# A change to a kernel

A Trainium2 kernel in raw Bass. Each change is traced through the code before it is run; then its result is given, and at the end why.

## The inputs

The reference program's inputs, by name, type and shape:

~~~text
x: float32 [32, 128, 128]
cond_1024: float32 [32, 128]
L0_cond_W_z: float32 [128, 128]
L0_cond_U_z: float32 [128, 128]
L0_cond_C_z: float32 [128, 128]
L0_cond_b_z: float32 [128]
L0_cond_W_r: float32 [128, 128]
L0_cond_U_r: float32 [128, 128]
L0_cond_C_r: float32 [128, 128]
L0_cond_b_r: float32 [128]
L0_cond_W: float32 [128, 128]
L0_cond_U: float32 [128, 128]
L0_cond_C: float32 [128, 128]
L0_cond_b: float32 [128]
L0_attn_W_in: float32 [128, 648]
L0_attn_conv_w: float32 [384, 16]
L0_attn_conv_b: float32 [384]
L0_attn_dt_bias: float32 [8]
L0_attn_A_log: float32 [8]
L0_attn_D: float32 [8]
L0_attn_init_states: float32 [8, 32, 64]
L0_attn_norm_w: float32 [256]
L0_attn_W_out: float32 [256, 128]
L0_attn_W_nl: float32 [128, 128]
L0_attn_b_nl: float32 [128]
L0_cond2_WQ_w: float32 [128, 1024]
L0_cond2_WQ_b: float32 [1024]
L0_cond2_WK_w: float32 [128, 1024]
L0_cond2_WK_b: float32 [1024]
L0_cond2_WV_w: float32 [128, 1024]
L0_cond2_WV_b: float32 [1024]
L0_cond2_WO_w: float32 [1024, 128]
L0_cond2_WO_b: float32 [128]
L0_ffn_router_kernel_DE: float32 [128, 8]
L0_ffn_kernel_gating_EDF: float32 [8, 128, 256]
L0_ffn_kernel_up_EDF: float32 [8, 128, 256]
L0_ffn_kernel_down_EFD: float32 [8, 256, 128]
L1_cond_Wx: float32 [128, 512]
L1_cond_Wh: float32 [128, 512]
L1_cond_b: float32 [512]
L1_attn_wq: float32 [128, 128]
L1_attn_bq: float32 [128]
L1_attn_wk: float32 [128, 128]
L1_attn_bk: float32 [128]
L1_attn_wv: float32 [128, 128]
L1_attn_bv: float32 [128]
L1_attn_wo: float32 [128, 128]
L1_attn_bo: float32 [128]
L1_attn_rel_bias: float32 [32, 16]
L1_cond2_Wx: float32 [128, 512]
L1_cond2_Wh: float32 [128, 512]
L1_cond2_b: float32 [512]
L1_ffn_sw1: float32 [128, 256]
L1_ffn_sw2: float32 [128, 256]
L1_ffn_sw3: float32 [256, 128]
L1_ffn_ew1: float32 [8, 128, 256]
L1_ffn_ew2: float32 [8, 128, 256]
L1_ffn_ew3: float32 [8, 256, 128]
L1_ffn_rw: float32 [128, 8]
L1_ffn_rb: float32 [8]
~~~

## The kernel

This version passes the check below. Parts that the changes do not touch are left out, as marked.

~~~python
import concourse.bass as bass
from concourse import mybir
from contextlib import ExitStack
F32 = mybir.dt.float32
F32R = mybir.dt.float32r
BF16 = mybir.dt.bfloat16
ALU = mybir.AluOpType
ACT = mybir.ActivationFunctionType
AX = mybir.AxisListType
class Tok:
    def __init__(self, sem, step):
        self.sem, self.step, self.used, self.value = sem, step, False, None
class Counter:
    def __init__(self, prog, name):
        self.h = prog.ctx.enter_context(prog.nc.semaphore(name))
        self.count = 0
class Prog:
    ENG = ("tensor", "scalar", "vector", "gpsimd", "sync")
    def __init__(self, nc, ctx):
        self.nc, self.ctx = nc, ctx
        self.q = {e: [] for e in self.ENG}
    def sb(self, name, shape, dt=F32):
        return self.ctx.enter_context(self.nc.sbuf_tensor(name, shape, dt))
    def bank(self, name):
        return self.ctx.enter_context(self.nc.psum_tensor(name, [128, 512], F32))
    def counter(self, name):
        return Counter(self, name)
    def put(self, eng, counter, fn, waits, step=1):
        tok = Tok(counter, step)
        flat = []
        def take(w):
            if isinstance(w, (list, tuple)):
                for x in w:
                    take(x)
            elif w is not None:
                w.used = True
                flat.append(w)
# ... lines 38 to 42 left out
    def emit(self):
# ... lines 44 to 49 left out
        for e in self.ENG:
            def body(eng, e=e):
                seen = {}
                for fn, waits, tok in self.q[e]:
# ... lines 54 to 62 left out
                    if tok.used:
                        ins.then_inc(tok.sem.h, tok.step)
            blocks = {"tensor": block.tensor, "scalar": block.scalar, "vector": block.vector,
                            "gpsimd": block.gpsimd, "sync": block.sync}
            blocks[e](body)
class Stage:
    def __init__(self, p, name):
        self.p, self.name, self.c, self.latest = p, name, {}, {}
    def put(self, eng, fn, waits):
        if eng not in self.c:
            self.c[eng] = self.p.counter(f"s_{self.name}_{eng}")
        t = self.latest[eng] = self.p.put(eng, self.c[eng], fn, waits)
        return t
    def end(self):
        return list(self.latest.values())
    def mm(self, out, lhsT, rhs, start, stop, *waits):
        return self.put("tensor", lambda e: e.matmul(out, lhsT, rhs, start=start, stop=stop, skip_group_check=True), waits)
    def tr(self, out, in_, ident, *waits):
        return self.put("tensor", lambda e: e.transpose(out, in_, ident), waits)
    def act(self, out, in_, func, *waits, bias=0.0, scale=1.0):
        return self.put("scalar", lambda e: e.activation(out, in_, func, bias=bias, scale=scale), waits)
    def actsum(self, out, in_, func, total, *waits):
        return self.put("scalar", lambda e: e.activation(out, in_, func, accum_out=total), waits)
    def tt(self, out, a, b, op, *waits, eng="vector"):
        return self.put(eng, lambda e: e.tensor_tensor(out, a, b, op), waits)
    def ts(self, out, a, s1, s2, op0, op1, *waits, eng="vector"):
        if op1 is None:
            return self.put(eng, lambda e: e.tensor_scalar(out, a, s1, None, op0), waits)
        return self.put(eng, lambda e: e.tensor_scalar(out, a, s1, s2, op0, op1), waits)
    def stt(self, out, a, s, b, op0, op1, *waits):
        return self.put("vector", lambda e: e.scalar_tensor_tensor(out=out, in0=a, scalar=s, in1=b, op0=op0, op1=op1), waits)
    def cp(self, out, a, *waits, eng="vector"):
        return self.put(eng, lambda e: e.tensor_copy(out, a), waits)
    def red(self, out, a, op, *waits):
        return self.put("vector", lambda e: e.tensor_reduce(out, a, axis=AX.X, op=op), waits)
    def recip(self, out, a, *waits):
        return self.put("vector", lambda e: e.reciprocal(out, a), waits)
    def memset(self, out, v, *waits, eng="gpsimd"):
        return self.put(eng, lambda e: e.memset(out, v), waits)
    def sel(self, out, in_, op, fill, base, pattern, cm, *waits):
        return self.put("gpsimd", lambda e: e.affine_select(out=out, in_=in_, compare_op=op, fill=fill, base=base,
                                                            pattern=pattern, channel_multiplier=cm), waits)
def run(*lanes):
    lanes = [list(x) if isinstance(x, tuple) else [x, 1] for x in lanes]
    while lanes:
        for l in list(lanes):
            for _ in range(l[1]):
                try:
                    next(l[0])
                except StopIteration:
                    lanes.remove(l)
                    break
NB, T, D = 32, 128, 128
N = NB * T
def bc(ap, axis, n):
    a = ap.unsqueeze(axis)
    shape = list(a.shape)
    shape[axis] = n
    return a.broadcast_to(shape)
def program(nc, I, out, only=None, dbg=None):
    ctx = ExitStack()
    with ctx:
        p = Prog(nc, ctx)
        K = Kernel(p, I, out)
        K.consts()
        if only is None:
            K.all()
        else:
            K.one(only, dbg)
        p.emit()
class Kernel:
    def __init__(self, p, I, out):
        self.p, self.I, self.out = p, I, out
        sb = p.sb
        self.X = sb("X", [128, NB, T])
        self.G = sb("G", [128, NB, T])
        self.bank = [p.bank(f"B{i}") for i in range(8)]
        self.tX = None
        self.tG = None
        self.ndma = 0
        self.open = []
        self.moefree = None
        self.cattfree = None
        self.wr = None
        self.cout = p.counter('s_out')
        self.tGfree = None
        self.work = sb("work", [128, 74 * 256])
        self.catt = sb("catt", [128, 36 * 256])
        self.wfree = []
        self.NT = 6
        self.CY = 4
        self.LD = 2
        self.VC = (1, 4, 7)
        self.R1 = 8
        self.R2 = 4
        self.R3 = 14
        self.R4 = 1
        self.R5 = 1
        self.WY = 2
        self.lag2 = 1
    def area(self, base, shape, dt=F32):
        n = 1
        for s in shape[1:]:
            n *= s
        words = n if dt == F32 else (n + 1) // 2
        t, at = base
        assert at + words <= t.shape[1], (at, words, t.shape)
        base[1] = at + words
        v = t[0:shape[0], at:at + words]
        if dt != F32:
            v = v.bitcast(dt)
        if len(shape) == 3:
            v = v.rearrange("p (a b) -> p a b", b=shape[2])
        elif len(shape) == 4:
            v = v.rearrange("p (a b c) -> p a b c", b=shape[2], c=shape[3])
        return v
    def load(self, dst, src, *waits, eng="sync", counter=None):
        if counter is None:
            self.ndma += 1
            counter = self.p.counter(f"s_ld{self.ndma}")
        return self.p.put(eng, counter, lambda e: e.dma_start(dst, src), waits, 16)
    def loads(self, pairs, *waits, eng="sync"):
        self.ndma += 1
        c = self.p.counter(f"s_ld{self.ndma}")
        for d, s in pairs:
            t = self.load(d, s, *waits, eng=eng, counter=c)
        return t
    def consts(self):
        p, I = self.p, self.I
        S = self.S0 = Stage(p, "const")
        sb = p.sb
        self.ident = sb("ident", [128, 128])
        self.identb = sb("identb", [128, 128], BF16)
        t = S.memset(self.ident[:], 0.0)
        self.tI = S.sel(self.ident[:], self.ident[:], ALU.not_equal, 1.0, 0, [[-1, 128]], 1, t)
        self.tIb = S.cp(self.identb[:], self.ident[:], self.tI, eng="gpsimd")
        self.tri = sb("tri", [128, 128])
        self.triq = sb("triq", [128, 128])
        self.low = sb("low", [128, 128])
        self.ones = sb("ones", [128, 128])
        t1 = S.memset(self.ones[:], 1.0)
        t = S.sel(self.tri[:], self.ones[:], ALU.is_ge, 0.0, 0, [[1, 128]], -1, t1)
        t2 = S.sel(self.low[:], self.ones[:], ALU.is_gt, 0.0, 0, [[-1, 128]], 1, t1)
        t3 = S.ts(self.triq[:], self.tri[:], 0.25, None, ALU.mult, None, t, eng="gpsimd")
        self.tTri = t3
        self.cond = sb("condt", [32, 128])
        self.condT = sb("condT", [128, 32])
        self.condT2 = sb("condT2", [128, 32])
        tl = self.load(self.cond[:], I["cond_1024"])
        B = self.bank[0]
        t = S.tr(B[:, 0:32], self.cond[:], self.ident[0:32, 0:32], tl, self.tI)
        self.tcond = S.act(self.condT[:], B[:, 0:32], ACT.Copy, t)
        self.tcond2 = S.act(self.condT2[:], B[:, 0:32], ACT.Copy, t, scale=2.0)
        self.tcond = self.tcond2
        self.gw = sb("gw", [128, 9, 128])
        self.gb = sb("gb", [128, 3])
        ws = ["L0_cond_W_z", "L0_cond_W_r", "L0_cond_W", "L0_cond_U_z", "L0_cond_U_r", "L0_cond_U",
              "L0_cond_C_z", "L0_cond_C_r", "L0_cond_C"]
        self.lgw = self.loads([(self.gw[:, i, :], I[n]) for i, n in enumerate(ws)] +
                              [(self.gb[:, i:i + 1], I[n].rearrange("(p o) -> p o", o=1))
                               for i, n in enumerate(["L0_cond_b_z", "L0_cond_b_r", "L0_cond_b"])])
    def load_x(self):
        S, I = self.S0, self.I
        w = [self.work, 0]
        xt = self.area(w, [128, NB, D])
        tok = []
        for u in range(4):
            tok.append(self.load(xt[:, u * 8:u * 8 + 8, :], I["x"][u * 8:u * 8 + 8].rearrange("b t d -> t b d"),
                                 eng="sync" if u % 2 else "scalar"))
        cur = {}
        for u in range(8):
            B = self.bank[2 + u % 4]
            for j in range(4):
                t = S.tr(B[:, j * 128:(j + 1) * 128], xt[:, 4 * u + j, :], self.ident[:], tok[u // 2], self.tI, cur.get(u % 4))
            dst = self.X[:, 4 * u:4 * u + 4, :].rearrange("p b t -> p (b t)")
            if u % 2:
                cur[u % 4] = S.cp(dst, B[:], t)
            else:
                cur[u % 4] = S.act(dst, B[:], ACT.Copy, t)
        self.tX = list(cur.values())
        self.wfree = self.tX
    def gru(self, banks=(6, 7), zbanks=(4, 5)):
        p, I = self.p, self.I
        S = Stage(p, "gru")
        gw, gb = self.gw, self.gb
        V = p.sb("gV", [128, 3, 32])
        tw = []
        for i in (0, 1, 3, 4, 5, 6, 7):
            tw.append(S.ts(gw[:, i, :], gw[:, i, :], 0.5, None, ALU.mult, None, self.lgw))
        tw = [tw[-1], S.ts(gb[:, 0:2], gb[:, 0:2], 0.5, None, ALU.mult, None, self.lgw)]
        B = self.bank[banks[0]]
        for g in range(3):
            t = S.mm(B[:, g * 32:g * 32 + 32], gw[:, 6 + g, :], self.condT[:], True, True, tw, self.tcond)
        for g in range(3):
            tV = S.act(V[:, g, :], B[:, g * 32:g * 32 + 32], ACT.Identity, t, bias=gb[:, g:g + 1])
        h = [p.sb(f"gh{i}", [128, 32]) for i in range(2)]
        th = p.sb("gth", [128, 2, 32])
        hh = p.sb("ghh", [128, 32])
        rh = p.sb("grh", [128, 32])
        zz = p.sb("gz", [128, 32])
        aa = p.sb("ga", [128, 32])
        zh = p.sb("gzh", [128, 32])
        th_ = S.memset(h[1][:], 0.0, eng="vector")
        free = [[tV, self.wfree], self.wfree]
        def pre(q):
            BR, BZ = self.bank[banks[q % 2]], self.bank[zbanks[q % 2]]
            R3 = BR[:, 0:256].rearrange("p (s g b) -> p s g b", s=4, g=2)
            Z3 = BZ[:, 0:128].rearrange("p (s b) -> p s b", s=4)
            xq = self.X[:, :, 4 * q:4 * q + 4].rearrange("p b s -> p s b")
            S.mm(BR[:, 0:256].rearrange("p (s c) -> p s c", s=4), self.ident[:],
                 bc(V[:, 1:3, :].rearrange("p g b -> p (g b)"), 1, 4), True, False, tV, self.tI, free[q % 2])
            S.mm(Z3, self.ident[:], bc(V[:, 0, :], 1, 4), True, False)
            yield
            for out, g in ((R3[:, :, 0, :], 1), (R3[:, :, 1, :], 2), (Z3, 0)):
                S.mm(out, gw[:, g, :], xq, False, False, tw, self.tX)
                if g:
                    yield
            yield
        for _ in pre(0):
            pass
        thm = th_
        tz0 = tz_ = tcopy = tzh = None
        gcopy = [None, None]
        for t in range(T):
            if t % 4 == 0 and t + 4 < T:
                ahead = pre(t // 4 + 1)
            q = (t // 4) % 2
            B, BZ = self.bank[banks[q]], self.bank[zbanks[q]]
            o, oz = (t % 4) * 64, (t % 4) * 32
            hp, hn = h[(t + 1) % 2][:], h[t % 2][:]
            m = self.mmh(S, B, o, gw[:, 4, :], hp, thm)
            mz = self.mmh(S, BZ, oz, gw[:, 3, :], hp)
            a1 = S.act(th[:, 1, :], B[:, o:o + 32], ACT.Tanh, m, thm)
            a0 = S.act(th[:, 0, :], BZ[:, oz:oz + 32], ACT.Tanh, mz, thm)
            trh = S.stt(rh[:], th[:, 1, :], 1.0, hp, ALU.add, ALU.mult, a1, thm)
            m = self.mmh(S, B, o + 32, gw[:, 5, :], rh[:], trh)
            if t + 4 < T or t % 4:
                next(ahead, None)
            a2 = S.act(hh[:], B[:, o + 32:o + 64], ACT.Tanh, m, tzh)
            tz_ = S.ts(zz[:], th[:, 0, :], 0.5, 0.5, ALU.mult, ALU.add, a0)
            t1 = S.tt(aa[:], zz[:], hp, ALU.mult, tz_)
            t1 = S.tt(aa[:], hp, aa[:], ALU.subtract, t1)
            tzh = S.tt(zh[:], zz[:], hh[:], ALU.mult, a2)
            thm = S.tt(hn, zh[:], aa[:], ALU.add, tzh, t1, gcopy[t % 2])
            free[q] = a2
            gcopy[t % 2] = S.cp(self.G[:, :, t], hn, thm, self.tGfree, eng="gpsimd")
            yield
        self.tG = gcopy
    def lstm(self, li, banks=(6, 7), obanks=(4, 5)):
        p, I = self.p, self.I
        S = Stage(p, f"lstm{li}")
        pre_ = "L1_cond" if li == 0 else "L1_cond2"
        if not hasattr(self, "lt"):
            self.lt = dict(lw=p.sb("lw", [128, 8, 128]), b3=p.sb("lb3", [128, 128], BF16), b4=p.sb("lb4", [4, 128]),
                           r4=p.sb("lr4", [4, 128]), q4=p.sb("lq4", [4, 128], BF16),
                           ind=p.sb("lind", [128, 4, 4, 32], BF16), H=[p.sb(f"lH{i}", [128, 32]) for i in range(2)],
                           Dc=p.sb("lD", [128, 32]), th=p.sb("lth", [128, 4, 32]), tc=p.sb("ltc", [128, 32]),
                           pp=p.sb("lp", [128, 32]), qq=p.sb("lq", [128, 32]))
            self.lfree = None
        lt, lfree = self.lt, self.lfree
        lw, b3, b4, r4, q4, ind, H = lt["lw"], lt["b3"], lt["b4"], lt["r4"], lt["q4"], lt["ind"], lt["H"]
        Dc, th, tc, pp, qq = lt["Dc"], lt["th"], lt["tc"], lt["pp"], lt["qq"]
        ld = self.loads([(lw[:, 0:4, :], I[pre_ + "_Wx"].rearrange("k (g e) -> k g e", g=4)),
                         (lw[:, 4:8, :], I[pre_ + "_Wh"].rearrange("k (g e) -> k g e", g=4)),
                         (b4[:, :], I[pre_ + "_b"].rearrange("(g e) -> g e", g=4))], lfree)
        tw = [S.ts(lw[:, 0:3, :], lw[:, 0:3, :], 0.5, None, ALU.mult, None, ld, eng="gpsimd"),
              S.ts(lw[:, 4:7, :], lw[:, 4:7, :], 0.25, None, ALU.mult, None, ld, eng="gpsimd"),
              S.ts(lw[:, 7, :], lw[:, 7, :], 0.5, None, ALU.mult, None, ld, eng="gpsimd")]
        t = S.ts(b4[:], b4[:], self.half3(S), None, ALU.mult, None, ld, self.thalf)
        z = S.memset(b3[:], 0.0, lfree)
        t1 = S.cp(b3[0:4, :], b4[:], t, z)
        t2 = S.tt(r4[:], b4[:], b3[0:4, :], ALU.subtract, t1)
        t3 = S.cp(b3[32:36, :], r4[:], t2)
        t4 = S.cp(q4[:], r4[:], t2)
        t5 = S.tt(r4[:], r4[:], q4[:], ALU.subtract, t4, t3)
        t6 = S.cp(b3[64:68, :], r4[:], t5)
        z = S.memset(ind[:], 0.0, lfree)
        for base in (0, 32, 64):
            v = ind[base:base + 4]
            z = S.sel(v, v, ALU.not_equal, 1.0, 0, [[0, 4], [-1, 4], [0, 32]], 1, z)
        tb = [t3, t6, z]
        tD = S.memset(Dc[:], 0.0, z)
        free = [self.wfree, self.wfree]
        def pre(q):
            BF, BO = self.bank[banks[q % 2]], self.bank[obanks[q % 2]]
            F3 = BF[:, 0:384].rearrange("p (s g b) -> p s g b", s=4, g=3)
            O3 = BO[:, 0:128].rearrange("p (s b) -> p s b", s=4)
            xq = self.X[:, :, 4 * q:4 * q + 4].rearrange("p b s -> p s b")
            S.mm(F3[:, :, 0:2, :], b3[0:68, :], ind[0:68, :, 0:2, :], True, False, tb, free[q % 2])
            S.mm(F3[:, :, 2, :], b3[0:68, :], ind[0:68, :, 3, :], False, False)
            S.mm(O3, b3[0:68, :], ind[0:68, :, 2, :], True, False)
            for out, g in ((F3[:, :, 0, :], 0), (F3[:, :, 1, :], 1), (F3[:, :, 2, :], 3), (O3, 2)):
                S.mm(out, lw[:, g, :], xq, False, False, tw, self.tX)
                yield
        yield
        for _ in pre(0):
            pass
        thm = S.cp(H[1][:], self.condT2[:], lfree, self.tcond2)
        ttc = None
        gcopy = [None, None]
        for t in range(T):
# ... lines 364 to 366 left out
            B, BO = self.bank[banks[q]], self.bank[obanks[q]]
            o, oo = (t % 4) * 96, (t % 4) * 32
            hp, hn = H[(t + 1) % 2][:], H[t % 2][:]
            for i, g in enumerate((0, 1, 3)):
                m = self.mmh(S, B, o + 32 * i, lw[:, 4 + g, :], hp, thm)
            mo = self.mmh(S, BO, oo, lw[:, 6, :], hp)
            if t + 4 < T or t % 4:
                next(ahead, None)
            a1 = S.act(th[:, 0:3, :].rearrange("p g b -> p (g b)"), B[:, o:o + 96], ACT.Tanh, m, thm)
            ao = S.act(th[:, 3, :], BO[:, oo:oo + 32], ACT.Tanh, mo, thm)
            t1 = S.stt(pp[:], th[:, 0, :], 1.0, th[:, 2, :], ALU.add, ALU.mult, a1)
            t2 = S.stt(qq[:], th[:, 1, :], 1.0, Dc[:], ALU.add, ALU.mult, tD, a1)
            tD = S.stt(Dc[:], qq[:], 0.5, pp[:], ALU.mult, ALU.add, t1, t2, ttc)
            ttc = S.act(tc[:], Dc[:], ACT.Tanh, tD, thm, scale=0.5)
            thm = S.stt(hn, th[:, 3, :], 1.0, tc[:], ALU.add, ALU.mult, ttc, ao, gcopy[t % 2])
            free[q] = [a1, ao]
            gcopy[t % 2] = S.cp(self.G[:, :, t], hn, thm, self.tGfree, eng="gpsimd")
            yield
        self.tG = gcopy
        self.lfree = S.end()
    def mmh(self, S, B, o, w, h, *waits):
        for j in range(0, 128, 32):
            t = S.mm(B[j:j + 32, o:o + 32], w[:, j:j + 32], h, False, True, *waits)
        return t
    def half3(self, S):
        if not hasattr(self, "h3"):
            self.h3 = self.p.sb("h3", [4, 1])
            t = self.S0.memset(self.h3[:], 0.5)
            self.thalf = self.S0.sel(self.h3[:], self.h3[:], ALU.not_equal, 1.0, -3, [[0, 1]], 1, t)
        return self.h3[:]
    def mamba_prep(self):
        p, I = self.p, self.I
        sb = p.sb
        S = Stage(p, "mprep")
# ... lines 401 to 413 left out
        pairs = [(self.win[:], I["L0_attn_W_in"]),
# ... lines 415 to 417 left out
                 (self.cw[:], I["L0_attn_conv_w"].rearrange("(c p) k -> p c k", p=128)),
                 (self.dtb[:], bc(I["L0_attn_dt_bias"], 0, 128)),
                 (self.alog[:], bc(I["L0_attn_A_log"], 0, 128)),
                 (self.h0[:], I["L0_attn_init_states"].rearrange("(c h) q n -> (h q) c n", c=2))]
        for c in range(2):
            pairs.append((self.nw[:, c:c + 1], I["L0_attn_norm_w"][c * 128:c * 128 + 128].rearrange("(p o) -> p o", o=1)))
            for j in range(4):
                pairs.append((self.dcol[32 * j:32 * j + 32, c:c + 1],
                              bc(I["L0_attn_D"][4 * c + j:4 * c + j + 1], 0, 32)))
        for c in range(3):
            pairs.append((self.cb[:, c:c + 1], I["L0_attn_conv_b"][c * 128:c * 128 + 128].rearrange("(p o) -> p o", o=1)))
# ... lines 429 to 432 left out
        for c in range(2):
            t = S.ts(self.dg[:, c, :], self.ident[:], self.dcol[:, c:c + 1], None, ALU.mult, None, t, self.tI)
        self.tap = self.area([self.work, 74 * 256 - 3 * self.NT * 128], [128, 3 * self.NT, 128])
        for c in range(3):
            for k in range(self.NT):
                tg = S.ts(self.tap[:, c * self.NT + k, :], self.ident[:], self.cw[:, c, k:k + 1], None, ALU.mult, None,
                          ld, self.tI)
        t = [t, tg]
        B = self.bank[1]
        for c in range(2):
            tm = S.tr(B[0:64, c * 128:c * 128 + 128], self.h0[:, c, :], self.ident[:], ld, self.tI)
        t2 = S.act(self.h0T[:], B[0:64, 0:256], ACT.Copy, tm, scale=0.5)
        t3 = S.act(self.alog[:], self.alog[:], ACT.Exp, ld)
# ... lines 446 to 448 left out
    def mamba_dt(self, bs=range(NB)):
        p = self.p
        S = Stage(p, "mdt")
        n0, n = bs[0], len(bs)
        if not hasattr(self, "adt"):
            c = [self.catt, 6144]
            self.adt, self.dth, self.ec, self.q1, self.q2, self.q3 = (self.area(c, [128, NB, 8]) for _ in range(6))
        B = self.bank[0]
        s = slice(n0, n0 + n)
        P = B[:, 0:8 * n].rearrange("p (b h) -> p b h", h=8)
        for i, b in enumerate(bs):
            tm = S.mm(P[:, i, :], self.G[:, b, :], self.win[:, 640:648], True, True, self.tG, self.tmw)
        x, e, z, q = self.dth[:, s, :], self.q1[:, s, :], self.q2[:, s, :], self.q3[:, s, :]
        t = S.tt(x, P, bc(self.dtb[:], 1, n), ALU.add, tm)
        t = S.stt(e, x, -1.0, x, ALU.mult, ALU.min, t)
        t = S.act(e, e, ACT.Exp, t)
# ... lines 465 to 479 left out
        yield
        t = S.tt(a, x, bc(self.alog[:], 1, n), ALU.mult, t)
        t = S.ts(a, a, 2.0, None, ALU.mult, None, t)
        P2 = B[:, 256:256 + 8 * n].rearrange("p (b h) -> p b h", h=8)
# ... lines 484 to 486 left out
        self.tdt = [t, t2]
    def mamba(self, bs=range(NB), workers=2):
        self.tdt = None
        w = [self.work, 0]
        units = [list(bs)[i:i + 4] for i in range(0, len(bs), 4)]
        self.cvb = [self.area(w, [128, 3, 512]) for _ in range(3)]
        self.c0b = [self.area(w, [128, 512]) for _ in range(3)]
        self.cvready, self.cvfree = {}, {}
        gens = [self.mamba_conv(units, w), (self.mamba_dt(bs), 2)]
        gens += [self.mamba_worker(k, units, w) for k in range(workers)]
        self.done = []
        return gens
    def mamba_conv(self, units, w):
        S = Stage(self.p, "mconv")
        self.open.append(S)
        ar = lambda *s, dt=F32: self.area(w, list(s), dt)
        XP = [ar(128, 4, 144) for _ in range(3)]
        th = [ar(128, 512) for _ in range(2)]
        NT = self.NT
        BI, BT = self.bank[6], self.bank[7]
# ... lines 507 to 510 left out
        pend = None
        for u, un in enumerate(units):
            while u >= 3 and u - 3 not in self.cvfree:
                yield
            Gu = self.G[:, un[0]:un[0] + 4, :].rearrange("p b t -> p (b t)")
# ... lines 516 to 518 left out
            for c in range(3):
                X, th_ = XP[n % 3], th[n % 2]
                t = S.mm(BI[:], self.win[:, 256 + c * 128:384 + c * 128], Gu, True, True, fI, self.tG, self.tmw)
                fI = tx = S.act(X[:, :, 16:144], BI[:].rearrange("p (b t) -> p b t", b=4), ACT.Copy, t, fX[n % 3])
                yield
                for k in range(NT):
                    t = S.mm(BT[:], self.tap[:, c * NT + k, :], X[:, :, 1 + k:129 + k], k == 0, k == NT - 1, tx, fT)
                acc = cv[:, c, :].rearrange("p (b t) -> p b t", b=4)
                fT = t = S.act(cv[:, c, :], BT[:], ACT.Identity, t, fcv, bias=self.cb[:, c:c + 1])
# ... lines 528 to 530 left out
                th2 = [t, t]
                for k in range(NT, 16):
                    for i in range(2):
                        b2 = slice(2 * i, 2 * i + 2)
                        th2[i] = S.stt(acc[:, b2, :], X[:, b2, 1 + k:129 + k], self.cw[:, c, k:k + 1], acc[:, b2, :],
                                       ALU.mult, ALU.add, th2[i])
                    if (k - NT) % self.CY == self.CY - 1:
                        yield
                t = th2
                fX[n % 3] = t
                def silu(t=t, c=c, th_=th_, n=n, cv=cv, C0=C0, u=u, tks=tks, fcv=fcv):
                    ta = S.act(th_, cv[:, c, :], ACT.Tanh, t, fth[n % 2], scale=0.5)
                    if c < 2:
                        t1 = S.stt(cv[:, c, :], th_, 1.0, cv[:, c, :], ALU.add, ALU.mult, ta)
                    else:
                        t1 = S.stt(C0[0:64, :], th_[64:128, :], 1.0, cv[64:128, c, :], ALU.add, ALU.mult, ta, fcv)
                        t1 = S.stt(cv[0:64, c, :], th_[0:64, :], 1.0, cv[0:64, c, :], ALU.add, ALU.mult, ta)
                    fth[n % 2] = t1
                    tks.append(t1)
                    if c == 2:
                        self.cvready[u] = tks
# ... lines 552 to 556 left out
    def mamba_worker(self, wk, units, w):
        p = self.p
        S = Stage(p, f"mamba{wk}")
        self.open.append(S)
        ar = lambda *s, dt=F32: self.area(w, list(s), dt)
        B0, B1, B2 = self.bank[3 * wk:3 * wk + 3]
        wc = [self.catt, wk * 3072]
        E = [self.area(wc, [128, 8, 128]) for _ in range(2)]
# ... lines 565 to 580 left out
        def decay(n):
            b, k = seq[n], n % 2
            e, z = E[k], zt[k]
            ef = e.rearrange("p h t -> p (h t)")
            t = S.tt(e, bc(self.tri[:], 1, 8), bc(self.adt[:, b, :], 2, 128), ALU.mult, self.tdt, fE[k], eng="gpsimd")
            yield
            t1 = S.mm(B1[:], self.low[:], ef[:, 0:512], True, True, t, fb[1])
# ... lines 588 to 592 left out
            t = S.mm(B1[:, 0:256], self.G[:, b, :], self.win[:, 0:256], True, True, fb[1])
            t = S.act(z, B1[:, 0:256], ACT.Tanh, t, fz[k], scale=0.5)
            fb[1] = tz = S.stt(z, z, 1.0, B1[:, 0:256], ALU.add, ALU.mult, t)
            ahead[n] = [e1, e2, tz]
# ... lines 597 to 600 left out
        for u in range(wk, len(units), 2):
            un = units[u]
            while u not in self.cvready:
                yield
            tth = [self.cvready[u], self.wfree]
            cv, C0 = self.cvb[u % 3], self.c0b[u % 3]
            ub = slice(un[0], un[0] + 4)
            Gu = self.G[:, ub, :].rearrange("p b t -> p (b t)")
            for j, b in enumerate(un):
                ts_ = slice(j * 128, j * 128 + 128)
                n += 1
                nxt = decay(n + 1) if n + 1 < len(seq) else iter(())
                e, k = E[n % 2], n % 2
                e1, e2, tz = ahead.pop(n)
                S.mm(B2[:, 256:384], cv[0:64, 2, ts_], C0[0:64, ts_], True, True, tth, fb[2])
                for c in range(2):
                    t = S.tr(B2[:, c * 128:c * 128 + 128], cv[:, c, ts_], self.ident[:], tth, self.tI)
                tcbm = S.tt(cbm[:], B2[:, 256:384], self.triq[:], ALU.mult, t, tE, self.tTri)
                txd = S.tt(xdt[:].rearrange("p (h q) -> p h q", h=8), B2[:, 0:256].rearrange("p (h q) -> p h q", h=8),
                           bc(self.dth[:, b, :], 2, 32), ALU.mult, t, tY)
                fb[2] = [tcbm, txd]
                next(nxt, None)
                tE = S.tt(e, e, bc(cbm[:], 1, 8), ALU.mult, e1, e2, tcbm, eng="gpsimd")
                yield
                next(nxt, None)
                yield
                for c in range(2):
                    S.mm(B0[:, c * 128:c * 128 + 128], cv[:, c, ts_], self.dg[:, c, :], c == 0, False, fb[0])
                S.mm(B0[:, 256:512], C0[0:64, ts_], self.h0T[:], False, False)
                yield
                next(nxt, None)
                for h in range(8):
                    for r in range(0, 128, 32):
                        t = S.mm(B0[r:r + 32, h * 32:h * 32 + 32], e[:, h, r:r + 32], xdt[:, h * 32:h * 32 + 32],
                                 False, True, tE, txd)
                fE[k] = tY = t
                y = y4[:, j, :]
                y3 = y.rearrange("p (h q) -> p h q", h=8)
                t = S.tt(y3, B0[:, 256:512].rearrange("p (h q) -> p h q", h=8), bc(self.ec[:, b, :], 2, 32), ALU.mult,
                         t, self.tdt, t_yT)
                t = S.tt(y, y, B0[:, 0:256], ALU.add, t)
# ... lines 642 to 653 left out
            for h in range(2):
                for j in (2 * h, 2 * h + 1):
                    for c in range(2):
                        t = S.tr(B2[:, (j % 2) * 256 + c * 128:(j % 2) * 256 + c * 128 + 128], y4[:, j, c * 128:c * 128 + 128],
                                 self.ident[:], trs, fb[2])
                t_yT = t
                fb[2] = S.act(yT[:, :, h * 256:h * 256 + 256].rearrange("p c (j t) -> p j c t", j=2),
# ... lines 661 to 678 left out
            Xu = self.X[:, ub, :].rearrange("p b t -> p (b t)")
            t3 = S.stt(Xu, B1[:], self.bnl[:], Xu, ALU.add, ALU.add, t2, self.tX)
            fb[1] = t3
            t4 = S.tt(Xu, Xu, Gu, ALU.add, t3, eng="gpsimd")
            self.done.append(t4)
            yield
    def cond2_prep(self, banks=(0, 1)):
        p, I = self.p, self.I
        S = Stage(p, "cprep")
# ... lines 688 to 694 left out
        self.avo = ar(16, NB, 128)
        self.a0 = [ar(16, 512) for _ in range(2)]
        w = [self.work, 54 * 256]
        WV = self.area(w, [128, 8, 128])
# ... lines 699 to 707 left out
        W = lambda n: I[n].rearrange("k (c m) -> k c m", c=8)
# ... lines 709 to 717 left out
        z2 = S.memset(avb, 0.0, self.wfree)
        t = S.sel(self.blk[:], self.ones[:, 0:2], ALU.is_ge, 0.0, 0, [[-64, 2]], 1, self.tI, self.tIb, self.tTri)
        self.tblk = S.sel(self.blk[:], self.blk[:], ALU.is_ge, 0.0, 63, [[64, 2]], -1, t)
        t = S.memset(self.selc[:], 0.0)
        for part in range(3):
            t = S.sel(self.selc[:], self.selc[:], ALU.not_equal, 1.0, -16 * part, [[-1, 16], [0, 64]], 1, t)
        self.tsel = t
        B0, B1 = self.bank[banks[0]], self.bank[banks[1]]
        for c in range(8):
            S.mm(B0[:, c * 32:c * 32 + 32], self.WK[:, c, :], self.condT[:], True, True, ld, self.tcond, self.wfree)
# ... lines 728 to 735 left out
        for g in range(2):
            for i in range(4):
                t = S.tr(B1[:, i * 128:i * 128 + 128], self.WQ[:, 4 * g + i, :], self.ident[:], ld, self.tI, f1, self.wfree)
            f1 = S.act(wqT[:, 4 * g:4 * g + 4, :].rearrange("p c m -> p (c m)"), B1[:], ACT.Copy, t)
        tb = S.cp(bqb, bc(self.ckc[:, 0, :], 2, 128), ld)
        for c in range(8):
            t = S.mm(B0[:, c * 64:c * 64 + 64], wqT[:, c, :], akb[:, c].rearrange("p i b -> p (i b)"), True, True, f0, f1)
# ... lines 743 to 762 left out
        self.tb0, self.tb1 = f
    def cond2(self, bs=range(NB), workers=2):
        w = [self.work, 0]
        units = [list(bs)[i:i + 4] for i in range(0, len(bs), 4)]
        self.done = []
        return [self.cond2_worker(k, units[k::workers], w) for k in range(workers)]
    def cond2_worker(self, wk, units, w):
        S = Stage(self.p, f"cond2{wk}")
        free = self.wfree if wk else self.wlow
        self.open.append(S)
        ar = lambda *s, dt=F32: self.area(w, list(s), dt)
        Bs = self.bank[3 * wk + 2]
        ring = [self.bank[i] for i in (3 * wk, 3 * wk + 1, 6 + wk)]
        KP = ar(128, 8, 4, 130)
        pr = [ar(128, 512) for i in range(5)]
# ... lines 778 to 780 left out
        R = ar(128, 64, 4)
        A = ar(128, 4 * 3, 48, dt=BF16)
        AT = ar(48, 3, 512, dt=BF16)
        a0 = self.a0[wk]
        att = [ar(128, 512) for i in range(2)]
        tpad = S.memset(KP[:, :, :, 0:1], 0.0, free)
        tpad = S.memset(KP[:, :, :, 129:130], 0.0, free, tpad)
        fs = [self.tb0, self.tb1, self.tcw, free]
        fr = [fs] * 3
        r_ = 0
        fKP = [free] * 8
        fpr = [free] * 5
        x = 0
        tex = tA = tAT = ta0 = None
# ... lines 795 to 797 left out
        for un in units:
            ub = slice(un[0], un[0] + 4)
            Xu = self.X[:, ub, :].rearrange("p b t -> p (b t)")
            S3 = Bs[:, 0:256].rearrange("p (b h j) -> p b h j", b=4, h=16)
            for i, b in enumerate(un):
                for r in range(0, 128, 32):
                    t = S.mm(S3[r:r + 32, i, :, 0], self.X[:, b, r:r + 32], self.Gak[:, b, :], i == 0, False,
                             fs, self.tcw, self.tX)
            for c in range(8):
                iq, ik = r_ % 3, (r_ + 1) % 3
                r_ += 2
                Bq, Bk = ring[iq], ring[ik]
                tk = S.mm(Bk[:], self.WK[:, c, :], Xu, True, True, fr[ik], self.tcw, self.tX)
                tq = S.mm(Bq[:], self.WQ[:, c, :], Xu, True, True, fr[iq])
                fr[ik] = tk = S.act(KP[:, c, :, 1:129], Bk[:].rearrange("p (b t) -> p b t", b=4), ACT.Identity, tk, fKP[c],
# ... lines 813 to 822 left out
                for j in range(3):
                    for i in range(4):
                        for r in range(0, 128, 32):
                            ts = S.mm(S3[r:r + 32, i, 2 * c:2 * c + 2, j + 1],
                                      pr[xs[j]][:, i * 128 + r:i * 128 + r + 32], self.blk[:], False, False,
                                      tp[j], self.tblk)
                    fpr[xs[j]] = ts
# ... lines 830 to 834 left out
            t = S.red(m, sc, ALU.max, t)
            t = S.tt(sc, sc, bc(m, 2, 4), ALU.subtract, t)
            t = S.act(sc, sc, ACT.Exp, t, scale=0.125)
            t = S.red(sm, sc, ALU.add, t)
            t = S.recip(sm, sm, t)
            t = S.tt(sc, sc, bc(sm, 2, 4), ALU.mult, t)
            Av = A.rearrange("p (b j) (q h) -> p b j q h", b=4, q=3)
            Sv = sc.rearrange("p (b h) j -> p b j h", b=4)
            Rb = R.rearrange("p x y -> p (x y)").rearrange("p (b j h) -> p b j h", b=4, j=4)
            A3, S3_, R3 = (lambda k: Av[:, :, :, k, :]), Sv[:, :, 1:4, :], Rb[:, :, 1:4, :]
            ta = S.cp(A3(0), S3_, t, tAT)
            tb = S.tt(R3, S3_, A3(0), ALU.subtract, ta)
            ta = S.cp(A3(1), R3, tb)
            tb = S.tt(R3, R3, A3(1), ALU.subtract, ta)
            tA = S.cp(A3(2), R3, tb)
            yield
            yield
            for i in range(4):
                t1 = S.tr(Bs[0:16, i * 128:i * 128 + 128], Sv[:, i, 0, :], self.ident[:], t, self.tI)
            ta0 = S.act(a0, Bs[0:16, :], ACT.Copy, t1, ta0)
            fs = ta0
            tAT_r = []
# ... lines 857 to 865 left out
            yield
            for i, b in enumerate(un):
                to = S.mm(Bs[:, i * 128:i * 128 + 128], self.avo[:, b, :], a0[:, i * 128:i * 128 + 128], i == 0, False,
                          ta0, fs, self.tavo)
            tex = to
            late = []
            def wo(c, av, t):
                def go():
                    nonlocal to
                    fatt[c % 2] = to = S.mm(Bs[:], self.WO[:, c, :], av, False, c == 7, t)
                return go
            for c in range(8):
# ... lines 878 to 899 left out
                fpr[xs[0]] = fpr[xs[1]] = t3
                t3 = S.tt(av, av, u2, ALU.add, t3, prods[2], eng="vector" if c in self.VC else "gpsimd")
                fpr[xs[2]] = t3
                late.append(wo(c, av, t3))
# ... lines 904 to 911 left out
    def moe_load(self, li):
        I, E = self.I, 8 + li
# ... lines 914 to 918 left out
        self.trw = self.loads([(self.rw[:], I[("L0_ffn_router_kernel_DE", "L1_ffn_rw")[li]])] +
                              ([(self.rb[:], bc(I["L1_ffn_rb"], 0, 128))] if li else []))
        self.twe = []
        for e in range(E):
            g, u, d = (I[ng][e], I[nu][e], I[nd][e]) if e < 8 else (I["L1_ffn_sw1"], I["L1_ffn_sw2"], I["L1_ffn_sw3"])
            self.twe.append(self.loads([(self.wraw[:, e, 0:256], g), (self.wraw[:, e, 256:512], u),
                                        (self.wraw[:, e, 512:768].rearrange("p (c d) -> p c d", c=2),
                                         d.rearrange("(c f) d -> f c d", c=2))],
                                       self.moefree, eng=("sync", "scalar")[e % 2] if li == 0 else "sync"))
    def moe_route(self, li, bs, bank, w):
        p = self.p
        S = Stage(p, f"route{li}")
# ... lines 931 to 943 left out
        m1, m2, q1, q2 = (ar(128, n) for _ in range(4))
        Wp = ar(128, n, 24, dt=BF16)
        WT = ar(24, n * 128, dt=BF16)
        B = self.bank[bank]
        P = B[:, 0:8 * n].rearrange("p (b e) -> p b e", e=8)
# ... lines 949 to 994 left out
        return WT
    def moe(self, li, bs=range(NB)):
        self.moe_load(li)
        self.done = []
        return [self.moe_lane(li, bs)]
    def moe_lane(self, li, bs):
        w = [self.work, 0]
        ar = lambda *s, dt=F32: self.area(w, list(s), dt)
        WT = self.moe_route(li, bs, 5, w)
        yield
        S = Stage(self.p, f"moe{li}")
# ... lines 1006 to 1008 left out
        NH = 4
        hh = [ar(128, 512) for _ in range(NH)]
# ... lines 1011 to 1017 left out
        bank = self.bank
        BG, BU, BO, BW = bank[0:2], bank[2:4], bank[4:6], bank[6:8]
# ... lines 1020 to 1026 left out
        E = 8 + li
# ... lines 1028 to 1030 left out
        def mm3(out, a, b, start, stop, *waits):
            S.mm(out, a[0], b[0], start, False, *waits)
            S.mm(out, a[0], b[1], False, False)
            return S.mm(out, a[1], b[0], False, stop)
        def split(n):
            d, x = wr[n % 2], self.wraw[:, n % E, :]
            t = S.act(d[0][:], x, ACT.Copy, self.twe[n % E], fwr[n % 2])
            return [t, S.tt(d[1][:], x, d[0][:].bitcast(F32), ALU.subtract, t)]
        late = []
        def down(e, fc, q, k, th, un, n):
# ... lines 1041 to 1043 left out
            B = BO[q]
# ... lines 1045 to 1061 left out
        def part(e, fc, q, m, t3, un, n):
            def go():
                t4 = S.act(hr[m][0][:], hh[m], ACT.Copy, t3, fhr[m])
                fh[m] = t5 = S.tt(hr[m][1][:], hh[m], hr[m][0][:].bitcast(F32), ALU.subtract, t4, eng="gpsimd")
                late.append((e, fc, q, m, [t4, t5], un, n))
            return go
# ... lines 1068 to 1070 left out
        for gi, grp in enumerate(groups):
# ... lines 1072 to 1075 left out
            for e in range(E):
                a = wr[n % 2]
                twn = tw
                for q, un in enumerate(grp):
                    b = [x[:] for x in gr[q]]
                    u = 2 * gi + q
                    if e < 8:
                        W_ = BW[q]
                        tW = S.mm(W_[:], self.selw[:, e, :], WT[:, u * 512:u * 512 + 512], True, True, self.tWT,
                                  self.tselw, fW[q])
                    for fc in range(2):
                        i, m = k % 2, k % NH
                        G_, U_ = BG[i], BU[i]
# ... lines 1089 to 1120 left out
    def attn_prep(self, bank=0, waits=None):
        p, I = self.p, self.I
        S = Stage(p, "aprep")
# ... lines 1124 to 1143 left out
        B = self.bank[bank]
        for i in range(4):
            t = S.tr(B[:, i * 128:i * 128 + 128], raw[:, i, :], self.ident[:], ld, self.tI, waits, self.tcond)
        for i in range(4):
            f = S.act(self.awT[i], B[:, i * 128:i * 128 + 128], ACT.Copy, t)
# ... lines 1149 to 1183 left out
    def attn(self, bs=range(NB), workers=2):
        w = [self.work, 0]
        self.scr = [[self.p.nc.dram_tensor(f"scr{k}{i}", [128, 3, 256], BF16, kind="Internal").ap() for i in range(2)]
                    for k in range(workers)]
        units = [list(bs)[i:i + 2] for i in range(0, len(bs), 2)]
        self.done = []
        return [self.attn_worker(k, units[k::workers], w) for k in range(workers)]
    def attn_worker(self, wk, units, w):
        S = Stage(self.p, f"attn{wk}")
        self.open.append(S)
        ar = lambda *s, dt=F32: self.area(w, list(s), dt)
        banks = self.bank[3 * wk:3 * wk + 3]
# ... lines 1196 to 1200 left out
        Q = ar(51, 16, 256, dt=BF16)
        Kt = ar(51, 16, 256, dt=BF16)
        V = ar(128, 2 * 16, 96)
# ... lines 1204 to 1207 left out
        P = [self.aP[2 * wk + i] for i in range(2)]
# ... lines 1209 to 1218 left out
        def pv(i, g, k, te):
            def go():
# ... lines 1221 to 1226 left out
                if g == 3:
                    tpv = t
                    O = B2[:, 0:144].rearrange("p (h d) -> p h d", h=16)
# ... lines 1230 to 1234 left out
        def transpose(i, t):
            nonlocal to
            to = t1 = S.tr(B2[:, 256:384], o, self.ident[:], t)
            f[2] = S.act(oT[:, i * 128:i * 128 + 128], B2[:, 256:384], ACT.Copy, t1, toT)
# ... lines 1239 to 1344 left out
        def go(gens):
            run(*gens)
            e = [s.end() for s in self.open]
            self.open = []
            return e
# ... lines 1350 to 1370 left out
        t1 = self.load(self.X[:], self.I["dX"])
# ... lines 1372 to 1390 left out
def host_consts():
    import numpy as np
    oh = np.zeros((32, 512), np.float32)
    for j in range(255):
        oh[bucket(j - 127), j] = 1.0
        oh[bucket(j - 127), 256 + 254 - j] = 1.0
    return {"onehot": oh}
def bucket(n):
    import numpy as np
    if n < 16:
        return max(n, 0)
    v = np.log(np.float32(n) / np.float32(16)).astype(np.float32) / np.float32(np.log(128 / 16)) * np.float32(16)
    return min(16 + int(v), 31)
_INS = ['x', 'cond_1024', 'L0_cond_W_z', 'L0_cond_U_z', 'L0_cond_C_z', 'L0_cond_b_z', 'L0_cond_W_r', 'L0_cond_U_r',
# ... lines 1405 to 1412 left out
def kernel(**inputs):
# ... lines 1414 to 1421 left out
    for name, v in data.items():
        a = _np.ascontiguousarray(v)
        arrays[f"in_{name}"] = a
        args[name] = nc.dram_tensor(f"in_{name}", a.shape, _mybir.dt.from_np(a.dtype), kind="ExternalInput").ap()
    out = nc.dram_tensor("out_0", (NB, T, D), F32, kind="ExternalOutput").ap()
# ... lines 1427 to 1430 left out
~~~

## The check

Each version is built for the chip and then run in the instruction-level simulator with its race detector on. The run must end, and the outputs must be finite and agree with the reference within bounds. A version can fail by a data race, a semaphore race, a deadlock, NaN or inf, wrong values, a read of memory that it has not written, or a refusal by the build. The simulator fills memory that was never written with NaN and refuses most reads of bytes that still belong to an earlier tile.

## Change 1, to the kernel above

~~~diff
--- before.py
+++ after.py
@@ -149,7 +149,7 @@
         self.work = sb("work", [128, 74 * 256])
         self.catt = sb("catt", [128, 36 * 256])
         self.wfree = []
-        self.NT = 6
+        self.NT = 5
         self.CY = 4
         self.LD = 2
         self.VC = (1, 4, 7)
@@ -241,7 +241,7 @@
                 cur[u % 4] = S.act(dst, B[:], ACT.Copy, t)
         self.tX = list(cur.values())
         self.wfree = self.tX
-    def gru(self, banks=(6, 7), zbanks=(4, 5)):
+    def gru(self, zbanks=(4, 5), rbanks=(6, 7), hbanks=(2, 3)):
         p, I = self.p, self.I
         S = Stage(p, "gru")
         gw, gb = self.gw, self.gb
@@ -250,7 +250,7 @@
         for i in (0, 1, 3, 4, 5, 6, 7):
             tw.append(S.ts(gw[:, i, :], gw[:, i, :], 0.5, None, ALU.mult, None, self.lgw))
         tw = [tw[-1], S.ts(gb[:, 0:2], gb[:, 0:2], 0.5, None, ALU.mult, None, self.lgw)]
-        B = self.bank[banks[0]]
+        B = self.bank[rbanks[0]]
         for g in range(3):
             t = S.mm(B[:, g * 32:g * 32 + 32], gw[:, 6 + g, :], self.condT[:], True, True, tw, self.tcond)
         for g in range(3):
@@ -265,44 +265,48 @@
         th_ = S.memset(h[1][:], 0.0, eng="vector")
         free = [[tV, self.wfree], self.wfree]
         def pre(q):
-            BR, BZ = self.bank[banks[q % 2]], self.bank[zbanks[q % 2]]
-            R3 = BR[:, 0:256].rearrange("p (s g b) -> p s g b", s=4, g=2)
-            Z3 = BZ[:, 0:128].rearrange("p (s b) -> p s b", s=4)
             xq = self.X[:, :, 4 * q:4 * q + 4].rearrange("p b s -> p s b")
-            S.mm(BR[:, 0:256].rearrange("p (s c) -> p s c", s=4), self.ident[:],
-                 bc(V[:, 1:3, :].rearrange("p g b -> p (g b)"), 1, 4), True, False, tV, self.tI, free[q % 2])
-            S.mm(Z3, self.ident[:], bc(V[:, 0, :], 1, 4), True, False)
-            yield
-            for out, g in ((R3[:, :, 0, :], 1), (R3[:, :, 1, :], 2), (Z3, 0)):
+            for g, bs in enumerate((zbanks, rbanks, hbanks)):
+                out = self.bank[bs[q % 2]][:, 0:128].rearrange("p (s b) -> p s b", s=4)
+                S.mm(out, self.ident[:], bc(V[:, g, :], 1, 4), True, False, tV, self.tI, free[q % 2])
                 S.mm(out, gw[:, g, :], xq, False, False, tw, self.tX)
-                if g:
+                if g < 2:
                     yield
-            yield
+            tpre[q % 2] = S.latest["tensor"]
+            yield
+        tpre = [None, None]
         for _ in pre(0):
             pass
         thm = th_
-        tz0 = tz_ = tcopy = tzh = None
+        tz_ = tzh = maa = mzh = None
         gcopy = [None, None]
         for t in range(T):
             if t % 4 == 0 and t + 4 < T:
                 ahead = pre(t // 4 + 1)
             q = (t // 4) % 2
-            B, BZ = self.bank[banks[q]], self.bank[zbanks[q]]
-            o, oz = (t % 4) * 64, (t % 4) * 32
+            BR, BZ, BH = self.bank[rbanks[q]], self.bank[zbanks[q]], self.bank[hbanks[q]]
+            o = (t % 4) * 32
             hp, hn = h[(t + 1) % 2][:], h[t % 2][:]
-            m = self.mmh(S, B, o, gw[:, 4, :], hp, thm)
-            mz = self.mmh(S, BZ, oz, gw[:, 3, :], hp)
-            a1 = S.act(th[:, 1, :], B[:, o:o + 32], ACT.Tanh, m, thm)
-            a0 = S.act(th[:, 0, :], BZ[:, oz:oz + 32], ACT.Tanh, mz, thm)
+            if t:
+                m = self.mmh(S, BR, o, gw[:, 4, :], zh[:], tzh)
+                mz = mzh = self.mmh(S, BZ, o, gw[:, 3, :], zh[:])
+            else:
+                m = mz = None
+            a1 = S.act(th[:, 1, :], BR[:, o:o + 32], ACT.Tanh, m, thm, tpre[q] if not t % 4 else None)
+            a0 = S.act(th[:, 0, :], BZ[:, o:o + 32], ACT.Tanh, mz, thm)
             trh = S.stt(rh[:], th[:, 1, :], 1.0, hp, ALU.add, ALU.mult, a1, thm)
-            m = self.mmh(S, B, o + 32, gw[:, 5, :], rh[:], trh)
+            m = self.mmh(S, BH, o, gw[:, 5, :], rh[:], trh)
             if t + 4 < T or t % 4:
                 next(ahead, None)
-            a2 = S.act(hh[:], B[:, o + 32:o + 64], ACT.Tanh, m, tzh)
+            a2 = S.act(hh[:], BH[:, o:o + 32], ACT.Tanh, m, tzh)
             tz_ = S.ts(zz[:], th[:, 0, :], 0.5, 0.5, ALU.mult, ALU.add, a0)
-            t1 = S.tt(aa[:], zz[:], hp, ALU.mult, tz_)
+            t1 = S.tt(aa[:], zz[:], hp, ALU.mult, tz_, maa)
             t1 = S.tt(aa[:], hp, aa[:], ALU.subtract, t1)
-            tzh = S.tt(zh[:], zz[:], hh[:], ALU.mult, a2)
+            tzh = S.tt(zh[:], zz[:], hh[:], ALU.mult, a2, mzh)
+            if t + 1 < T:
+                q1, s1 = ((t + 1) // 4) % 2, (t + 1) % 4
+                self.mmh(S, self.bank[rbanks[q1]], s1 * 32, gw[:, 4, :], aa[:], t1)
+                maa = self.mmh(S, self.bank[zbanks[q1]], s1 * 32, gw[:, 3, :], aa[:])
             thm = S.tt(hn, zh[:], aa[:], ALU.add, tzh, t1, gcopy[t % 2])
             free[q] = a2
             gcopy[t % 2] = S.cp(self.G[:, :, t], hn, thm, self.tGfree, eng="gpsimd")
~~~

### Trace

1. The hunks in order.
- `self.NT = 5`: the number of convolution taps on the tensor engine. It touches `self.tap` at the top of `work`.
- `gru(zbanks=(4,5), rbanks=(6,7), hbanks=(2,3))`: banks 2 and 3 are new to the GRU.
- The conditioning matmul uses `rbanks[0]`, bank 6, as before.
- `pre(q)`: each gate has its own bank, columns 0:128. `tpre[q % 2]` stores the last tensor token.
- Loop: the products with `hp` become products with `zh` and `aa`, the latter issued one step early. `maa` and `mzh` guard the overwrites.

2. NT. The tap base moves from 18944 - 2304 = 16640 to 18944 - 1920 = 17024 words, so the area shrinks from below. Its width 3*5 = 15 matches `c * self.NT + k` up to 14. The tensor engine takes k = 0..4 with `stop` at k = 4; the vector loop takes k = 5..15. All sixteen taps occur once. With CY = 4, yields come at k = 8 and 12, two of them; NT = 6 also gave two (9 and 13). The remaining conv lines are left out; the printed ones stay consistent.

3. Algebra. `aa = hp - z*hp`, `zh = z*hh`, `hn = zh + aa`. Therefore U·h(t-1) = U·zh(t-1) + U·aa(t-1), and both parts enter the same columns. At t = 0, h is the memset zero, so skipping the product is right. The scaling by 0.5 of `gw` 3 and 4 is linear and still applies. The candidate gate still uses `gw[:, 5, :]` with `rh`, and `rh` still comes from full `hp`.

4. Does the early `aa` product meet an initialised accumulator? At t = 0, `ahead = pre(1)`; calls at t = 0, 1, 2 emit gates z, r, h for banks 5, 7, 3. The call at t = 3 merely ends the generator. The `aa` product at t = 3 has q1 = 1, s1 = 0 and is issued after that. Its target columns 0:32 of banks 7 and 5 already carry identity and x products. Middle trip t = 63: q1 = 0, filled by `pre(16)` during t = 60..62. At t = 123 the target is `pre(31)`, made at t = 120. At t = 127, `if t + 1 < T` suppresses it. Matmuls start and complete in program order, so the tensor queue gives this ordering.

5. Accumulation flags. Each bank sees one `start=True`, the identity matmul over all 128 columns and all partitions. The Trainium skill's PSUM page says this clears the bits of the whole bank and sets those written. Could a later start clear a live group? Separate banks per gate and parity mean a new start only comes at the next `pre` of that parity. The `mmh` pieces all use `start=False` and add to set bits.

6. Is the bank drained when that start comes? `pre(2)` runs at t = 4 and waits `free[0]`, the a2 of t = 3. On the scalar queue a1 and a0 of t = 3 precede a2, and that queue is strict FIFO. So reads of banks 6, 4 and 2 are over. First use: bank 2 waits `free[0] = [tV, self.wfree]`, bank 3 waits `free[1] = self.wfree`. `wfree` is `tX`, which holds the last evacuation of each of banks 2..5 from `load_x`. Bank 6 also waits `tV`, the last reader of the conditioning product.

7. Tensor write against scalar read in one bank. The `aa` product for t+1 writes the bank a1(t) and a0(t) read when t%4 < 3. It waits `t1`, which follows `tz_` with its wait on a0; a0 follows a1. The two reads are done. The `zh` product waits `tzh`, which is behind a2. a2 may run during the `aa` product, but it reads BH, a different bank from BR and BZ. The next BH write waits `trh(t+1)`, behind a1(t+1) and hence behind a2(t). `pre` for the next group writes banks of the other parity. These closures are what make the new split into three bank pairs work.

8. Reader-side data. a1(t) waits `m`, the last BR product; a0 waits `mz`, the last BZ product, with the earlier `aa` products completed in order before it. At t = 0 both are None; a1 waits `tpre[0]`, set when `pre(0)` ran to exhaustion, and a0 sits behind that wait on the same queue. `take` ignores None. `tpre` is defined before the first `pre(0)` call, and item assignment needs no nonlocal.

9. Overwrites in SBUF.
- `aa`: first rewrite at t waits `maa`, the last tensor reader from t-1. The vector reader `hn(t-1)` is ordered through a0's wait on `thm`.
- `zh`: rewritten with a wait on `mzh`, the BZ product that reads zh(t-1); the BR reads are earlier on the tensor queue.
- `rh`: rewritten after a1(t), which waits on `m(t)`, later than the `rh` product of t-1. For t = 1 this `m` exists.
- `h`: the tensor engine no longer reads it. `hn` overwrites h(t-2), whose vector readers precede `thm(t-1)`, and whose gpsimd copy is waited through `gcopy[t % 2]`.
- `th`, `zz`, `hh`: old readers precede `thm(t-1)` or `tzh`, both waited.

10. Can the new waits close a cycle? The tensor order in trip t is zh product (tzh of t-1), rh product (trh of t), `pre` pieces (old a2), aa product (t1 of t). The vector order is trh, tz_, the two aa writes, tzh, thm. tzh needs a2, which needs the rh product issued before the aa product; it does not need the aa product. `maa` is from the preceding trip. No cycle, at t = 0, 63 or 127.

11. Operand legality. `bc(V[:, g, :], 1, 4)` is [128, 4, 32] against an output of the same shape, the form gate z already had. `zh[:]` and `aa[:]` are fp32 [128, 32] SBUF tensors like `h`. Quadrant-sized outputs in `mmh` are unchanged.

12. Users of banks 2 and 3 around the GRU. Printed preparations use bank 1 (`mamba_prep`), banks 0 and 1 by default (`cond2_prep`) and 0 (`attn_prep`). Afterwards the mamba work on banks 2 and 3 depends on G through `tG`, after every a2. `all` and `one` are left out, so which lanes run beside the GRU and how it is called is not visible.

13. Weighing. No printed line shows a fault. The riskiest new access is the early `aa` product into a bank that the scalar engine has just read; its wait on `t1`, behind `tz_` and a0, closes it. The remaining doubt is the unseen caller and its lanes on banks 2 and 3. The forecast is a pass.

Verdict before the run: it passes the check (chance of passing: 88 in 100).

### Result

The version passed the check.

## Why change 1 passed

A near version failed with a data race:

~~~text
PsumBankConflict: PSUM bank conflict (core 0): PE WRITE(B6) and the earlier Activation READ(B6) both use PSUM bank 6, partitions 0-31, and nothing orders them: the earlier instruction is Activation instruction #37 and engine PE is only synchronized with Activation instructions through #36.
Prior Instruction I-20869 : ACT Activation wait:S[s_gru_tensor]>=3 out=[dt.float32@ghh_set:[[32, 128], [1, 32]]] in=[dt.float32@B6_set+32:[[512, 128], [1, 32]], 0, 1, 0] func=ActivationFunctionType.Tanh  update:S[s_gru_scalar]++1
[cut]
~~~

From that version to this one (the hunks that bear on the fault; one other is left out):

~~~diff
--- before.py
+++ after.py
@@ -242,5 +242,5 @@
         self.tX = list(cur.values())
         self.wfree = self.tX
-    def gru(self, banks=(6, 7), zbanks=(4, 5)):
+    def gru(self, zbanks=(4, 5), rbanks=(6, 7), hbanks=(2, 3)):
         p, I = self.p, self.I
         S = Stage(p, "gru")
@@ -266,15 +266,10 @@
         free = [[tV, self.wfree], self.wfree]
         def pre(q):
-            BR, BZ = self.bank[banks[q % 2]], self.bank[zbanks[q % 2]]
-            R3 = BR[:, 0:256].rearrange("p (s g b) -> p s g b", s=4, g=2)
-            Z3 = BZ[:, 0:128].rearrange("p (s b) -> p s b", s=4)
             xq = self.X[:, :, 4 * q:4 * q + 4].rearrange("p b s -> p s b")
-            S.mm(BR[:, 0:256].rearrange("p (s c) -> p s c", s=4), self.ident[:],
-                 bc(V[:, 1:3, :].rearrange("p g b -> p (g b)"), 1, 4), True, False, tV, self.tI, free[q % 2])
-            S.mm(Z3, self.ident[:], bc(V[:, 0, :], 1, 4), True, False)
-            yield
-            for out, g in ((R3[:, :, 0, :], 1), (R3[:, :, 1, :], 2), (Z3, 0)):
+            for g, bs in enumerate((zbanks, rbanks, hbanks)):
+                out = self.bank[bs[q % 2]][:, 0:128].rearrange("p (s b) -> p s b", s=4)
+                S.mm(out, self.ident[:], bc(V[:, g, :], 1, 4), True, False, tV, self.tI, free[q % 2])
                 S.mm(out, gw[:, g, :], xq, False, False, tw, self.tX)
-                if g:
+                if g < 2:
                     yield
             tpre[q % 2] = S.latest["tensor"]
@@ -290,19 +285,19 @@
                 ahead = pre(t // 4 + 1)
             q = (t // 4) % 2
-            B, BZ = self.bank[banks[q]], self.bank[zbanks[q]]
-            o, oz = (t % 4) * 64, (t % 4) * 32
+            BR, BZ, BH = self.bank[rbanks[q]], self.bank[zbanks[q]], self.bank[hbanks[q]]
+            o = (t % 4) * 32
             hp, hn = h[(t + 1) % 2][:], h[t % 2][:]
             if t:
-                m = self.mmh(S, B, o, gw[:, 4, :], zh[:], tzh)
-                mz = mzh = self.mmh(S, BZ, oz, gw[:, 3, :], zh[:])
+                m = self.mmh(S, BR, o, gw[:, 4, :], zh[:], tzh)
+                mz = mzh = self.mmh(S, BZ, o, gw[:, 3, :], zh[:])
             else:
                 m = mz = None
-            a1 = S.act(th[:, 1, :], B[:, o:o + 32], ACT.Tanh, m, thm, tpre[q] if not t % 4 else None)
-            a0 = S.act(th[:, 0, :], BZ[:, oz:oz + 32], ACT.Tanh, mz, thm)
+            a1 = S.act(th[:, 1, :], BR[:, o:o + 32], ACT.Tanh, m, thm, tpre[q] if not t % 4 else None)
+            a0 = S.act(th[:, 0, :], BZ[:, o:o + 32], ACT.Tanh, mz, thm)
             trh = S.stt(rh[:], th[:, 1, :], 1.0, hp, ALU.add, ALU.mult, a1, thm)
-            m = self.mmh(S, B, o + 32, gw[:, 5, :], rh[:], trh)
+            m = self.mmh(S, BH, o, gw[:, 5, :], rh[:], trh)
             if t + 4 < T or t % 4:
                 next(ahead, None)
-            a2 = S.act(hh[:], B[:, o + 32:o + 64], ACT.Tanh, m, tzh)
+            a2 = S.act(hh[:], BH[:, o:o + 32], ACT.Tanh, m, tzh)
             tz_ = S.ts(zz[:], th[:, 0, :], 0.5, 0.5, ALU.mult, ALU.add, a0)
             t1 = S.tt(aa[:], zz[:], hp, ALU.mult, tz_, maa)
@@ -311,5 +306,5 @@
             if t + 1 < T:
                 q1, s1 = ((t + 1) // 4) % 2, (t + 1) % 4
-                self.mmh(S, self.bank[banks[q1]], s1 * 64, gw[:, 4, :], aa[:], t1)
+                self.mmh(S, self.bank[rbanks[q1]], s1 * 32, gw[:, 4, :], aa[:], t1)
                 maa = self.mmh(S, self.bank[zbanks[q1]], s1 * 32, gw[:, 3, :], aa[:])
             thm = S.tt(hn, zh[:], aa[:], ALU.add, tzh, t1, gcopy[t % 2])
~~~

The tightest point is the early `aa` product. `self.mmh(S, self.bank[rbanks[q1]], s1 * 32, gw[:, 4, :], aa[:], t1)` is issued while `a2` may still be reading. Its wait `t1` follows `tz_`, which waits on `a0`. The scalar queue is strict FIFO, so `a1` and `a0` are finished, but nothing yet covers `a2`.

Here `a2` reads `BH[:, o:o + 32]`, in banks 2 and 3, while the `aa` products write the `rbanks` and `zbanks`.

In the near version `a2` read `B[:, o + 32:o + 64]`, the same bank as the reset gate, and the `aa` product wrote `self.bank[banks[q1]]`. The message names a Tanh into `ghh` from `B6+32`, which is `a2` of t = 0. It says PE is synchronized only through Activation #36, likely `a0`. The PE write is not named; it is likely the `aa` product of t = 0 at column 64. Columns differ, the bank does not.

The deciding rule comes from the message and the PSUM skill page: two engines on one bank and quadrant need an order, whatever the columns. That page measures a TensorE write against a ScalarE read as an error on trn2, so the near version would likely do harm on a chip (not run).

The trace in hindsight. The forecast was right. Step 7 decided it: `t1` covers `a1` and `a0`, `a2` may overlap, and "it reads BH, a different bank from BR and BZ".

Two false details. Step 4 says `pre(31)` was "made at t = 120"; its z part is issued at t = 120, r at t = 121, h at t = 122, all before the use at t = 123. Step 5 says "Each bank sees one `start=True`"; each of the six banks gets 16 from `pre`, and bank 6 three more from the conditioning product, covered by `tV`. Neither alters the outcome.

Steps 2 and 12 left doubts on omitted lines: the rest of the convolution, and `all` with its lanes beside banks 2 and 3. The pass settles both for the simulator only.

To carry over. When a matmul is moved ahead of an activation in a recurrent loop, list every activation read its wait really covers, and check that any uncovered read lies in another PSUM bank or quadrant, not merely in other columns.
